# A change to a kernel

A Trainium2 kernel in raw Bass. Each change is traced through the code before it is run; then its result is given, and at the end why.

## The inputs

From the reference program:

~~~python
kernel_name = 'mk_seq_preln_d1_jaxref_r8_1d0f19'
_drawn_inputs = setup_inputs
def setup_inputs(seed: int=0):
    np.random.seed(seed)
    _w = jnp.asarray
    def _L0_attn_setup():
        import jax, jax.numpy as jnp
        import numpy as np
        B, T, D, H = (2, 256, 128, 16)
        DH = D // H
        ROPE_BASE = 10000.0
        def _rope(Xh, cos, sin):
            x0 = Xh[..., 0::2]
            x1 = Xh[..., 1::2]
            r0 = cos * x0 - sin * x1
            r1 = sin * x0 + cos * x1
            return jnp.stack((r0, r1), axis=-1).reshape(Xh.shape)
        key = jax.random.key(seed)
        ks = jax.random.split(key, 5)
        s = 1.0 / np.sqrt(D)
        return {'X': jax.random.normal(ks[0], (B, T, D), dtype=jnp.float32), 'W_q': jax.random.normal(ks[1], (D, D), dtype=jnp.float32) * s, 'W_k': jax.random.normal(ks[2], (D, D), dtype=jnp.float32) * s, 'W_v': jax.random.normal(ks[3], (D, D), dtype=jnp.float32) * s, 'W_o': jax.random.normal(ks[4], (D, D), dtype=jnp.float32) * s}
    _L0_attn_in = _L0_attn_setup()
    def _L0_ffn_setup():
        import jax, jax.numpy as jnp
        import numpy as np
        DIM = 128
        HIDDEN = 384
        SCALE = 1.0 / 127.0
        def _dequant(w_int, dtype):
            return w_int.astype(dtype) * jnp.asarray(SCALE, dtype)
        key = jax.random.key(seed)
        k_x, k_g, k_u, k_d = jax.random.split(key, 4)
        x = jax.random.normal(k_x, (4, 256, DIM), dtype=jnp.float32)
        w_gate = jax.random.randint(k_g, (HIDDEN, DIM), -127, 128, dtype=jnp.int32)
        w_up = jax.random.randint(k_u, (HIDDEN, DIM), -127, 128, dtype=jnp.int32)
        w_down = jax.random.randint(k_d, (DIM, HIDDEN), -127, 128, dtype=jnp.int32)
        return {'x': x, 'w_gate': w_gate, 'w_up': w_up, 'w_down': w_down}
    _L0_ffn_in = _L0_ffn_setup()
    _d = {'L0_attn_X': _L0_attn_in['X'], 'L0_attn_W_q': _L0_attn_in['W_q'], 'L0_attn_W_k': _L0_attn_in['W_k'], 'L0_attn_W_v': _L0_attn_in['W_v'], 'L0_attn_W_o': _L0_attn_in['W_o'], 'L0_ffn_w_gate': _L0_ffn_in['w_gate'], 'L0_ffn_w_up': _L0_ffn_in['w_up'], 'L0_ffn_w_down': _L0_ffn_in['w_down']}
    _x0 = _d['L0_attn_X']
    _d['L0_attn_X'] = jax.random.normal(jax.random.fold_in(jax.random.key(seed), 1), (4, 512, 128), dtype=_x0.dtype)
    del _x0
    return _d
def setup_inputs(seed=0):
    import zlib
    import numpy as np
    out = dict(_drawn_inputs(seed))
    spreads = {}
    factors = {}
    for name, (base, spread) in spreads.items():
        noise = np.random.default_rng([zlib.crc32(name.encode()), seed]).standard_normal(out[name].shape)
        drawn = base * np.exp(spread * noise) if base else spread * noise
        out[name] = jnp.asarray(drawn.astype(out[name].dtype))
    for name, factor in factors.items():
        out[name] = (out[name] * factor).astype(out[name].dtype)
    return out
~~~

## The kernel

This version passes the check below.

~~~python
from contextlib import ExitStack
import concourse.bass as bass
from concourse import mybir
B, T, D = 4, 512, 128
H, DH = 16, 8
P = 128
NB = T // P
HID = 384
NC = HID // P
UH = 4
G = H // UH
EPS = 1e-5
SCALE = float(DH) ** -0.5
W_SCALE = 1.0 / 127.0
MASKED = -1e30
Q_PART = [0, 0, 0, 1, 1, 2]
K_PART = [0, 1, 2, 0, 1, 0]
TERMS = len(Q_PART)
XR = TERMS * DH
MR = 3
NAT = [(3, a, 1) for a in range(4)] + [(2, a, 1) for a in range(4)] + [(1, 0, 2), (1, 2, 2), (0, 0, 4)]
STS = ([[(a, 0, 0)] for a in range(4)] + [[(a, 1, 0), (a, 3, 384)] for a in range(4)]
       + [[(2 * p, 2, 0), (2 * p + 1, 2, 256)] for p in range(2)])
PLACE = {(a, kb): (n, c) for n, pieces in enumerate(STS) for a, kb, c in pieces}
NN, NS = len(NAT), len(STS)
POS = 14
ST_AT = 4
PV_AT = {3: 0, 5: 1, 7: 3, 9: 2}
def layer_kernel(nc, X_d, WqT, WqsT, WkT, WksT, WvT, WoT, WgT, WuT, WdT, cos_d, sin_d, ident_d, mask_d, out_d):
    F32, BF16, I32 = mybir.dt.float32, mybir.dt.bfloat16, mybir.dt.int32
    ALU, ACT, AX = mybir.AluOpType, mybir.ActivationFunctionType, mybir.AxisListType
    x_v = X_d.rearrange("b (i p) d -> b p i d", p=P)
    out_v = out_d.rearrange("b (i p) d -> b p i d", p=P)
    q_scr = nc.dram_tensor("q_scr", [B, XR + MR, H, T], BF16, kind="Internal").ap()
    k_scr = nc.dram_tensor("k_scr", [B, XR, H, T], BF16, kind="Internal").ap()
    ctx = ExitStack()
    with ctx:
        def sb(name, shape, dt=F32):
            return ctx.enter_context(nc.sbuf_tensor(name, shape, dt))
        def sem(name):
            return ctx.enter_context(nc.semaphore(name))
        def bank(name):
            return ctx.enter_context(nc.psum_tensor(name, [P, T], F32))
        x_sb = sb("x_sb", [P, B * NB, D])
        w_proj = sb("w_proj", [P, 6, D])
        w_int = sb("w_int", [P, 3, HID], I32)
        w_ffn = sb("w_ffn", [P, 3, HID])
        cos, sin = sb("cos", [P, T]), sb("sin", [P, T])
        ident, ident16 = sb("ident", [P, P]), sb("ident16", [P, P], BF16)
        mask, mask16 = sb("mask", [P, P]), sb("mask16", [P, P], BF16)
        minus = sb("minus", [P, T], BF16)
        qx, kx = sb("qx", [P, H, T], BF16), sb("kx", [P, H, T], BF16)
        stats, mean_var, rstd = sb("stats", [P, NB, 6]), sb("mean_var", [P, NB, 2]), sb("rstd", [P, NB])
        stats2, mean_var2, rstd2 = sb("stats2", [P, NB, 6]), sb("mean_var2", [P, NB, 2]), sb("rstd2", [P, NB])
        power = sb("power", [P, NB])
        xn, xnT = sb("xn", [P, NB, D]), sb("xnT", [P, T])
        rot = sb("rot", [P, 4, T])
        rest = sb("rest", [P, 2, T])
        parts = sb("parts", [P, 2, 3, T], BF16)
        v_nat = sb("v_nat", [P, NB, D])
        v_aug = sb("v_aug", [P, NB, H, 32])
        m_row = sb("m_row", [P, UH * NB])
        m_rest = sb("m_rest", [P, UH * NB])
        m_parts = sb("m_parts", [P, 3, UH * NB], BF16)
        mT = sb("mT", [3 * UH * NB, P], BF16)
        pT = sb("pT", [P, 2, NS, T])
        o_sb = sb("o_sb", [P, 2, T])
        denom = sb("denom", [P, NB, 8])
        o_nat, oT = sb("o_nat", [P, NB, D]), sb("oT", [P, T])
        x2, xn2, xn2T = sb("x2", [P, NB, D]), sb("xn2", [P, NB, D]), sb("xn2T", [P, T])
        th, gated = sb("th", [P, T]), sb("gated", [P, T])
        hT = sb("hT", [P, NC, T])
        nat_b = [bank("nat0"), bank("nat1")]
        st_b = [bank("st0"), bank("st1")]
        o_b = [bank("o0"), bank("o1")]
        m_b = [bank("misc0"), bank("misc1")]
        x0_in, x_in, w_in, wi_in = sem("x0_in"), sem("x_in"), sem("w_in"), sem("wi_in")
        c_in, zero_w = sem("c_in"), sem("zero_w")
        ones_in, scr_q, scr_k = sem("ones_in"), sem("scr_q"), sem("scr_k")
        pair_in = [sem("pair0_in"), sem("pair1_in")]
        m_in = [sem("m_in0"), sem("m_in1")]
        stored = sem("stored")
        nat_done, st_done, pv_done, mt_done = sem("nat_done"), sem("st_done"), sem("pv_done"), sem("mt_done")
        xt_done, proj_done, ot_done, ont_done = sem("xt_done"), sem("proj_done"), sem("ot_done"), sem("ont_done")
        wo_done, x2t_done, gu_done, down_done = sem("wo_done"), sem("x2t_done"), sem("gu_done"), sem("down_done")
        max_done, rot_done, const_done = sem("max_done"), sem("rot_done"), sem("const_done")
        ln1, ln2, xn_done, xn2_done = sem("ln1"), sem("ln2"), sem("xn_done"), sem("xn2_done")
        denom_done, onat_done, x2_done = sem("denom_done"), sem("onat_done"), sem("x2_done")
        gated_done, h_done, y_done = sem("gated_done"), sem("h_done"), sem("y_done")
        exp_done, mtc_done, xtc_done, vc_done = sem("exp_done"), sem("mtc_done"), sem("xtc_done"), sem("vc_done")
        oc_done, ontc_done, x2tc_done, tanh_done = sem("oc_done"), sem("ontc_done"), sem("x2tc_done"), sem("tanh_done")
        clear_done, mp, mask_done = sem("clear_done"), sem("mp"), sem("mask_done")
        split, va_done, rs1_done, rs2_done = sem("split"), sem("va_done"), sem("rs1_done"), sem("rs2_done")
        MASKS = 5
        MP, SPLIT = 4, 5
        block = ctx.enter_context(nc.Block())
        @block.tensor
        def _(pe):
            def nat_step(u, g, i):
                j, a0, n = NAT[i]
                w = P * (j + 1)
                out = nat_b[(i + g * NN) % 2]
                pe.wait_ge(max_done, u * NN + i - 1) if not (isinstance(u, int) and u * NN + i < 2) else None
                o3 = out[:, 0:n * w].rearrange("p (a k) -> p a k", a=n)
                pe.matmul(o3[:, :, P * j:w], ident16[:, :],
                          mask16[:, :].unsqueeze(1).broadcast_to([P, n, P]) if n > 1 else mask16[:, :].unsqueeze(1),
                          start=True, stop=False, skip_group_check=True)
                for a in range(n):
                    h = UH * g + a0 + a
                    mm = pe.matmul(o3[:, a, :], qx[:, h, P * j:P * j + P], kx[:, h, 0:w],
                                   start=False, stop=True, skip_group_check=True)
                mm.then_inc(nat_done, 1)
            def st_step(u, b, g, i):
                if i == 0:
                    pe.wait_ge(m_in[g % 2], 16 * (G // 2 * b + g // 2 + 1))
                if not (isinstance(u, int) and u * NS + i < 2):
                    pe.wait_ge(exp_done, u * NS + i - 1)
                for a, kb, c in STS[i]:
                    h = UH * g + a
                    mm = pe.matmul(st_b[i % 2][:, c:c + T - P * kb], kx[:, h, P * kb:P * kb + P],
                                   qx[:, h, P * kb:T], start=True, stop=True)
                mm.then_inc(st_done, 1)
            def pv_step(u, g, kb, b, first):
                need = {0: 1, 1: 3, 3: 3, 2: 5}[kb]
                pe.wait_ge(mask_done, u * MASKS + need)
                if kb == 0 and g == 0:
                    pe.wait_ge(va_done, b + 1)
                if kb == 0 and g % 2 == 0 and not first:
                    pe.wait_ge(oc_done, 2 * b + g // 2 - 1)
                for a in range(UH):
                    n, c = PLACE[a, kb]
                    mm = pe.matmul(o_b[g // 2][32 * a:32 * a + 32, P * kb:T], v_aug[:, kb, UH * g + a, :],
                                   pT[:, g % 2, n, c:c + T - P * kb],
                                   start=(g % 2 == 0 and kb == 0), stop=(g % 2 == 1 and kb == 2),
                                   skip_group_check=True)
                if kb == 2:
                    mm.then_inc(pv_done, 1)
            def max_T(u):
                n = MP * (u + 1) if isinstance(u, int) else pe.to_reg(MP * (u + 1))
                pe.wait_ge(const_done, 1)
                pe.wait_ge(mp, n)
                pe.transpose(m_b[0][0:3 * UH * NB, 0:P // 2].bitcast(BF16),
                             m_parts[:, :, :].rearrange("p c m -> p (c m)"), ident16[:, :]).then_inc(mt_done, 1)
            def four_T(out, src, done):
                for i in range(NB):
                    mm = pe.transpose(out[:, P * i:P * i + P], src(i), ident[:, :])
                mm.then_inc(done, 1)
            def xn_T(b):
                pe.wait_ge(xn_done, b + 1)
                four_T(m_b[1], lambda i: xn[:, i, :], xt_done)
            def project(b, n):
                if n == 0:
                    pe.wait_ge(xtc_done, b + 1)
                if n < 4:
                    pe.matmul(m_b[n % 2][:, :], w_proj[:, n, :], xnT[:, :], start=True, stop=True).then_inc(proj_done, 1)
                else:
                    for i in range(NB):
                        mm = pe.matmul(m_b[0][:, P * i:P * i + P], xnT[:, P * i:P * i + P], w_proj[:, 4, :],
                                       start=True, stop=True)
                    mm.then_inc(proj_done, 1)
            def o_T(b, t):
                pe.wait_ge(oc_done, 2 * b + t + 1)
                four_T(m_b[1], lambda i: o_sb[:, t, P * i:P * i + P], ot_done)
            def on_T(b):
                pe.wait_ge(onat_done, 2 * b + 2)
                four_T(m_b[0], lambda i: o_nat[:, i, :], ont_done)
            def w_o(b):
                pe.wait_ge(ontc_done, b + 1)
                for i in range(NB):
                    mm = pe.matmul(m_b[1][:, P * i:P * i + P], oT[:, P * i:P * i + P], w_proj[:, 5, :],
                                   start=True, stop=True)
                mm.then_inc(wo_done, 1)
            def xn2_T(b):
                pe.wait_ge(xn2_done, b + 1)
                four_T(m_b[1], lambda i: xn2[:, i, :], x2t_done)
            def gate_up(b, c):
                if c == 0:
                    pe.wait_ge(x2tc_done, b + 1)
                else:
                    pe.wait_ge(h_done, NC * b + c)
                for n in range(2):
                    pe.matmul(m_b[n][:, :], w_ffn[:, n, P * c:P * c + P], xn2T[:, :],
                              start=True, stop=True).then_inc(gu_done, 1)
            def down(b):
                pe.wait_ge(h_done, NC * b + NC)
                for i in range(NB):
                    for c in range(NC):
                        mm = pe.matmul(m_b[0][:, P * i:P * i + P], hT[:, c, P * i:P * i + P],
                                       w_ffn[:, 2, P * c:P * c + P], start=(c == 0), stop=(c == NC - 1))
                mm.then_inc(down_done, 1)
            def body(b, first, last):
                for g in range(G):
                    u = b * G + g
                    for p in range(POS):
                        if p < NN and not (last and g == G - 1):
                            ng = (g + 1) % G
                            nb_ = b + 1 if g == G - 1 else b
                            if p == 0 and ng % 2 == 0:
                                pe.wait_ge(pair_in[ng // 2], 32 * (nb_ + 1))
                            nat_step(u + 1, ng, p)
                        if p in PV_AT and not (first and g == 0):
                            pv_step(u - 1, (g - 1) % G, PV_AT[p], b - 1 if g == 0 else b,
                                    first if g else False)
                        if p == 1:
                            if g == 0 and not first:
                                pe.wait_ge(mtc_done, u)
                                pe.wait_ge(y_done, b - 1)
                            if g == 1 and not last:
                                pe.wait_ge(rot_done, 4 * (b + 1) + 3)
                            if g == 1 and last:
                                pe.wait_ge(mtc_done, u)
                            if g == 2 and not last:
                                pe.wait_ge(vc_done, b + 2)
                            if g == 2 and last:
                                pe.wait_ge(ontc_done, b)
                            if g == 3 and not first:
                                pe.wait_ge(h_done, NC * (b - 1) + 2)
                            if g == 3 and first:
                                pe.wait_ge(mtc_done, u)
                            max_T(u)
                        if g == 0 and not last:
                            if p == 3:
                                if not first:
                                    pe.wait_ge(h_done, NC * (b - 1))
                                xn_T(b + 1)
                            if p == 5:
                                pe.wait_ge(mtc_done, u + 1)
                                project(b + 1, 0)
                            if p == 6:
                                project(b + 1, 1)
                            if p == 8:
                                pe.wait_ge(rot_done, 4 * (b + 1) + 1)
                                project(b + 1, 2)
                            if p == 9:
                                pe.wait_ge(rot_done, 4 * (b + 1) + 2)
                                project(b + 1, 3)
                        if g == 0 and not first and p == 12:
                            if last:
                                pe.wait_ge(h_done, NC * (b - 1))
                            else:
                                pe.wait_ge(rot_done, 4 * (b + 1) + 4)
                            o_T(b - 1, 0)
                        if g == 1 and not first:
                            if p == 3:
                                pe.wait_ge(onat_done, 2 * (b - 1) + 1)
                                o_T(b - 1, 1)
                            if p == 6:
                                pe.wait_ge(mtc_done, u + 1)
                                on_T(b - 1)
                            if p == 9:
                                w_o(b - 1)
                        if g == 1 and not last and p == 11:
                            if first:
                                pe.wait_ge(mtc_done, u + 1)
                            else:
                                pe.wait_ge(ontc_done, b)
                            project(b + 1, 4)
                        if g == 2 and not first:
                            if p == 4:
                                xn2_T(b - 1)
                            if p == 6:
                                pe.wait_ge(mtc_done, u + 1)
                                gate_up(b - 1, 0)
                            if p == 10:
                                gate_up(b - 1, 1)
                        if g == 3 and not first:
                            if p == 4:
                                pe.wait_ge(mtc_done, u + 1)
                                gate_up(b - 1, 2)
                            if p == 9:
                                down(b - 1)
                        if p >= ST_AT:
                            st_step(u, b, g, p - ST_AT)
            pe.wait_ge(const_done, 2)
            xn_T(0)
            pe.wait_ge(w_in, 16 * 6)
            project(0, 0)
            project(0, 1)
            pe.wait_ge(rot_done, 1)
            project(0, 2)
            pe.wait_ge(rot_done, 2)
            project(0, 3)
            pe.wait_ge(rot_done, 3)
            project(0, 4)
            pe.wait_ge(ones_in, 32)
            pe.wait_ge(pair_in[0], 32)
            for i in range(NN):
                nat_step(0, 0, i)
            pe.wait_ge(vc_done, 1)
            pe.wait_ge(rot_done, 4)
            pe.wait_ge(const_done, 3)
            body(0, True, False)
            with pe.Fori(1, B - 1) as b:
                body(b, False, False)
            body(B - 1, False, True)
            for kb in (0, 1, 3, 2):
                pv_step(B * G - 1, G - 1, kb, B - 1, False)
            pe.wait_ge(h_done, NC * (B - 1))
            o_T(B - 1, 0)
            pe.wait_ge(onat_done, 2 * B - 1)
            o_T(B - 1, 1)
            pe.wait_ge(y_done, B - 1)
            on_T(B - 1)
            w_o(B - 1)
            xn2_T(B - 1)
            for c in range(NC):
                gate_up(B - 1, c)
            down(B - 1)
        @block.vector
        def _(dve):
            def row_max(u, g, i):
                j, a0, n = NAT[i]
                w = P * (j + 1)
                dve.wait_ge(nat_done, u * NN + i + 1)
                if i == 0 and not (isinstance(u, int) and u == 0):
                    dve.wait_ge(mp, MP * u)
                dve.reduce_max(m_row[:, NB * a0 + j:NB * (a0 + n - 1) + j + 1:NB],
                               nat_b[(i + g * NN) % 2][:, 0:n * w].rearrange("p (a k) -> p a k", a=n),
                               AX.X).then_inc(max_done, 1)
            def moments(b, src, st, mv, step):
                for i in range(NB):
                    last = dve.bn_stats(st[:, i, :], src(i))
                last.then_inc(step, 1)
                n = 2 * b + 1 if isinstance(b, int) else dve.to_reg(2 * b + 1)
                dve.wait_ge(x0_in, 16)
                dve.wait_ge(step, n)
                for i in range(NB):
                    last = dve.bn_aggr(mv[:, i, :], st[:, i, :])
                last.then_inc(step, 1)
            def centre(b, src, mv, rs, dst, rstd_done, done):
                dve.wait_ge(rstd_done, 2 * b + 2)
                for i in range(NB):
                    last = dve.tensor_scalar(dst[:, i, :], src(i), mv[:, i, 0:1], rs[:, i:i + 1],
                                             ALU.subtract, ALU.mult)
                last.then_inc(done, 1)
            xs = x_sb[:, :, :].rearrange("p (b i) d -> p b i d", b=B)
            def moments1(b):
                moments(b, lambda i: xs[:, b, i, :], stats, mean_var, ln1)
            def centre1(b):
                if not (isinstance(b, int) and b == 0):
                    dve.wait_ge(xt_done, b)
                centre(b, lambda i: xs[:, b, i, :], mean_var, rstd, xn, rs1_done, xn_done)
            def moments2(b):
                moments(b, lambda i: x2[:, i, :], stats2, mean_var2, ln2)
            def centre2(b):
                centre(b, lambda i: x2[:, i, :], mean_var2, rstd2, xn2, rs2_done, xn2_done)
            def rotate(b, n):
                dve.wait_ge(proj_done, 5 * b + n + 1)
                if n % 2 == 0 and not (isinstance(b, int) and b == 0):
                    dve.wait_ge(split, SPLIT * (2 * (b - 1) + n // 2) + 1)
                dve.tensor_tensor(rot[:, n, :], m_b[n % 2][:, :], (cos if n % 2 == 0 else sin)[:, :],
                                  ALU.mult).then_inc(rot_done, 1)
            def normalise(b, t):
                dve.wait_ge(ot_done, 2 * b + t + 1)
                if t == 0 and not (isinstance(b, int) and b == 0):
                    dve.wait_ge(ont_done, b)
                o4 = m_b[1][:, :].rearrange("p (i a s e) -> p i a s e", i=NB, a=UH, s=2)
                dn = denom[:, :, :].rearrange("p i (a s) -> p i a s", s=2)
                dve.reciprocal(dn, o4[:, :, :, :, DH]).then_inc(denom_done, 1)
                dve.wait_ge(denom_done, 2 * b + t + 1)
                on = o_nat[:, :, :].rearrange("p i (t s a e) -> p i t s a e", t=2, s=2, a=UH)
                for s in range(2):
                    last = dve.tensor_tensor(on[:, :, t, s, :, :], o4[:, :, :, s, 0:DH],
                                             dn[:, :, :, s].unsqueeze(3).broadcast_to([P, NB, UH, DH]), ALU.mult)
                last.then_inc(onat_done, 1)
            def add_x(b):
                dve.wait_ge(wo_done, b + 1)
                if not (isinstance(b, int) and b == 0):
                    dve.wait_ge(stored, 16 * b)
                xs = x_sb[:, :, :].rearrange("p (b n) d -> p b (n d)", b=B)
                dve.tensor_tensor(x2[:, :, :].rearrange("p i d -> p (i d)"), m_b[1][:, :], xs[:, b, :],
                                  ALU.add).then_inc(x2_done, 1)
                dve.wait_ge(x2_done, b + 1)
            def hidden(b, c):
                dve.wait_ge(tanh_done, NC * b + c + 1)
                if not (isinstance(b, int) and b == 0) and c == 0:
                    dve.wait_ge(down_done, b)
                dve.scalar_tensor_tensor(gated[:, :], th[:, :], 1.0, m_b[0][:, :], ALU.add,
                                         ALU.mult).then_inc(gated_done, 1)
                dve.wait_ge(gated_done, NC * b + c + 1)
                dve.wait_ge(gu_done, 2 * (NC * b + c) + 2)
                dve.scalar_tensor_tensor(hT[:, c, :], gated[:, :], 0.5, m_b[1][:, :], ALU.mult,
                                         ALU.mult).then_inc(h_done, 1)
            def add_y(b):
                dve.wait_ge(down_done, b + 1)
                x2f = x2[:, :, :].rearrange("p i d -> p (i d)")
                dve.tensor_tensor(x2f, m_b[0][:, :], x2f, ALU.add).then_inc(y_done, 1)
            def body(b, first, last):
                for g in range(G):
                    u = b * G + g
                    for p in range(POS):
                        if p < NN and not (last and g == G - 1):
                            row_max(u + 1, (g + 1) % G, p)
                        if g == 0 and not last:
                            if p == 0:
                                moments1(b + 1)
                            if p == 2:
                                centre1(b + 1)
                            if p in (5, 6, 8, 9):
                                rotate(b + 1, (5, 6, 8, 9).index(p))
                        if g == 0 and p == 12 and not first:
                            normalise(b - 1, 0)
                        if g == 1 and not first:
                            if p == 3:
                                normalise(b - 1, 1)
                            if p == 9:
                                add_x(b - 1)
                                moments2(b - 1)
                        if g == 2 and not first and p == 3:
                            centre2(b - 1)
                        if g == 2 and not first and p in (6, 10):
                            hidden(b - 1, (6, 10).index(p))
                        if g == 3 and not first:
                            if p == 4:
                                hidden(b - 1, 2)
                            if p == 9:
                                add_y(b - 1)
            dve.wait_ge(x0_in, 16)
            moments1(0)
            centre1(0)
            dve.wait_ge(c_in, 64)
            dve.tensor_copy(ident16[:, :], ident[:, :]).then_inc(const_done, 1)
            dve.tensor_copy(mask16[:, :], mask[:, :]).then_inc(const_done, 1)
            for n in range(4):
                rotate(0, n)
            dve.wait_ge(wi_in, 16 * 3)
            dve.tensor_scalar(w_ffn[:, :, :], w_int[:, :, :], W_SCALE, None, ALU.mult).then_inc(const_done, 1)
            dve.wait_ge(x_in, 16 * (B - 1))
            for i in range(NN):
                row_max(0, 0, i)
            body(0, True, False)
            with dve.Fori(1, B - 1) as b:
                body(b, False, False)
            body(B - 1, False, True)
            normalise(B - 1, 0)
            normalise(B - 1, 1)
            add_x(B - 1)
            moments2(B - 1)
            centre2(B - 1)
            for c in range(NC):
                hidden(B - 1, c)
            add_y(B - 1)
        @block.scalar
        def _(act):
            def exp_step(u, g, i):
                act.wait_ge(st_done, u * NS + i + 1)
                if i == 0 and not (isinstance(u, int) and u < 2):
                    act.wait_ge(pv_done, u - 1)
                w = 512
                act.activation(pT[:, g % 2, i, 0:w], st_b[i % 2][:, 0:w], ACT.Exp, scale=SCALE).then_inc(exp_done, 1)
            def copy_out(dst, src, wait, n, done):
                act.wait_ge(wait, n)
                act.activation(dst, src, ACT.Copy).then_inc(done, 1)
            def max_rows(u, b, g):
                if not (isinstance(u, int) and u == 0):
                    act.wait_ge(m_in[(g - 1) % 2], 16 * (G // 2 * b + (g + 1) // 2))
                copy_out(mT[:, :], m_b[0][0:3 * UH * NB, 0:P // 2].bitcast(BF16), mt_done, u + 1, mtc_done)
            def xn_T(b):
                if not (isinstance(b, int) and b == 0):
                    act.wait_ge(proj_done, 5 * b)
                copy_out(xnT[:, :], m_b[1][:, :], xt_done, b + 1, xtc_done)
            def v_copy(b):
                if not (isinstance(b, int) and b == 0):
                    act.wait_ge(va_done, b)
                copy_out(v_nat[:, :, :].rearrange("p i d -> p (i d)"), m_b[0][:, :], proj_done, 5 * b + 5, vc_done)
            def o_copy(b, t):
                if not (isinstance(b, int) and b == 0):
                    act.wait_ge(ot_done, 2 * (b - 1) + t + 1)
                copy_out(o_sb[:, t, :], o_b[t][:, :], pv_done, G * b + 2 * t + 2, oc_done)
            def on_T(b):
                copy_out(oT[:, :], m_b[0][:, :], ont_done, b + 1, ontc_done)
            def xn2_T(b):
                copy_out(xn2T[:, :], m_b[1][:, :], x2t_done, b + 1, x2tc_done)
            def tanh(b, c):
                act.wait_ge(gu_done, 2 * (NC * b + c) + 1)
                if not (isinstance(b, int) and b == 0 and c == 0):
                    act.wait_ge(gated_done, NC * b + c)
                act.activation(th[:, :], m_b[0][:, :], ACT.Tanh, scale=0.5).then_inc(tanh_done, 1)
            def body(b, first, last):
                for g in range(G):
                    u = b * G + g
                    for p in range(POS):
                        if p == 0 and g == 3:
                            o_copy(b, 0)
                        if p == 1:
                            max_rows(u, b, g)
                        if g == 0 and not last and p == 3:
                            xn_T(b + 1)
                        if g == 0 and not first and p == 9:
                            o_copy(b - 1, 1)
                        if g == 1 and not first and p == 6:
                            on_T(b - 1)
                        if g == 1 and not last and p == 11:
                            v_copy(b + 1)
                        if g == 2 and not first:
                            if p == 4:
                                xn2_T(b - 1)
                            if p in (6, 10):
                                tanh(b - 1, (6, 10).index(p))
                        if g == 3 and not first and p == 4:
                            tanh(b - 1, 2)
                        if p >= ST_AT:
                            exp_step(u, g, p - ST_AT)
            xn_T(0)
            v_copy(0)
            body(0, True, False)
            with act.Fori(1, B - 1) as b:
                body(b, False, False)
            body(B - 1, False, True)
            o_copy(B - 1, 1)
            on_T(B - 1)
            xn2_T(B - 1)
            for c in range(NC):
                tanh(B - 1, c)
        @block.gpsimd
        def _(pool):
            def wait(signal, n):
                if not isinstance(n, int):
                    n = pool.to_reg(n)
                    pool.wait_ge(clear_done, 1)
                pool.wait_ge(signal, n)
            def split_max(u):
                wait(max_done, NN * (u + 1))
                if not (isinstance(u, int) and u == 0):
                    wait(mt_done, u)
                pool.tensor_copy(m_parts[:, 0, :], m_row[:, :]).then_inc(mp, 1)
                wait(mp, MP * u + 1)
                pool.tensor_tensor(m_rest[:, :], m_row[:, :], m_parts[:, 0, :], ALU.subtract).then_inc(mp, 1)
                wait(mp, MP * u + 2)
                pool.tensor_copy(m_parts[:, 1, :], m_rest[:, :]).then_inc(mp, 1)
                wait(mp, MP * u + 3)
                pool.tensor_tensor(m_parts[:, 2, :], m_rest[:, :], m_parts[:, 1, :], ALU.subtract).then_inc(mp, 1)
            def causal(u, g, n):
                lo, hi, cols, need = [(0, 4, [0], 4), (4, 8, [0, 384], 8), (8, 10, [0, 256], 10)][n]
                wait(exp_done, NS * u + need)
                for c in cols:
                    v = pT[:, g % 2, lo:hi, c:c + P]
                    pool.affine_select(out=v, in_=v, compare_op=ALU.is_ge, fill=0.0, base=0,
                                       pattern=[[0, hi - lo], [1, P]], channel_multiplier=-1).then_inc(mask_done, 1)
            def lay_values(b, first):
                wait(vc_done, b + 1)
                if not first:
                    wait(pv_done, G * b)
                va = v_aug[:, :, :, :].rearrange("p k (t s a) e -> p (k t) s a e", t=2, s=2)
                vn = v_nat[:, :, :].rearrange("p k (t s a e) -> p (k t) s a e", t=2, s=2, a=UH)
                for s in range(2):
                    last = pool.tensor_copy(va[:, :, s, :, 16 * s:16 * s + DH], vn[:, :, s, :, :])
                last.then_inc(va_done, 1)
            def split_rot(b, w):
                n = SPLIT * (2 * b + w)
                q = rest[:, w, :]
                wait(rot_done, 4 * b + 2 * w + 2)
                if not (isinstance(b, int) and b == 0):
                    wait((scr_q, scr_k)[w], 16 * TERMS * b)
                pool.tensor_tensor(q, rot[:, 2 * w, :], rot[:, 2 * w + 1, :], ALU.add).then_inc(split, 1)
                wait(split, n + 1)
                pool.tensor_copy(parts[:, w, 0, :], q).then_inc(split, 1)
                wait(split, n + 2)
                pool.tensor_tensor(q, q, parts[:, w, 0, :], ALU.subtract).then_inc(split, 1)
                wait(split, n + 3)
                pool.tensor_copy(parts[:, w, 1, :], q).then_inc(split, 1)
                wait(split, n + 4)
                pool.tensor_tensor(parts[:, w, 2, :], q, parts[:, w, 1, :], ALU.subtract).then_inc(split, 1)
            def root(b, mv, rs, step, done):
                wait(step, 2 * b + 2)
                pool.tensor_scalar(rs[:, :], mv[:, :, 1], EPS, None, ALU.add).then_inc(done, 1)
                wait(done, 2 * b + 1)
                pool.tensor_tensor(rs[:, :], rs[:, :], power[:, :], ALU.pow).then_inc(done, 1)
            def root1(b):
                if not (isinstance(b, int) and b == 0):
                    wait(xn_done, b)
                root(b, mean_var, rstd, ln1, rs1_done)
            def root2(b):
                root(b, mean_var2, rstd2, ln2, rs2_done)
            def body(b, first, last):
                for g in range(G):
                    u = b * G + g
                    if g == 0 and not last:
                        root1(b + 1)
                    if g == 2 and not first:
                        root2(b - 1)
                    causal(u, g, 0)
                    if not (last and g == G - 1):
                        split_max(u + 1)
                    if g == 1 and not last:
                        split_rot(b + 1, 1)
                    causal(u, g, 1)
                    causal(u, g, 2)
                    if g == 0:
                        lay_values(b, first)
                        if not last:
                            split_rot(b + 1, 0)
            pool.memset(minus[:, :], -1.0).then_inc(clear_done, 1)
            pool.memset(power[:, :], -0.5).then_inc(clear_done, 1)
            pool.memset(kx[:, :, :].rearrange("p h t -> p (h t)").bitcast(F32), 0.0).then_inc(clear_done, 1)
            pool.memset(qx[:, :, :].rearrange("p h t -> p (h t)").bitcast(F32), 0.0).then_inc(clear_done, 1)
            wait(clear_done, 4)
            root1(0)
            split_rot(0, 0)
            split_rot(0, 1)
            pool.memset(v_aug[:, :, :, :], 0.0).then_inc(clear_done, 1)
            wait(clear_done, 5)
            va = v_aug[:, :, :, :].rearrange("p k (t s a) e -> p (k t) s a e", t=2, s=2)
            for s in range(2):
                last = pool.memset(va[:, :, s, :, 16 * s + DH:16 * s + DH + 1], 1.0)
            last.then_inc(clear_done, 1)
            split_max(0)
            body(0, True, False)
            with pool.Fori(1, B - 1) as b:
                body(b, False, False)
            body(B - 1, False, True)
            root2(B - 1)
        @block.sync
        def _(sp):
            def scratch(b, w):
                sp.wait_ge(split, SPLIT * (2 * b + w + 1))
                scr, part, done = ((q_scr, Q_PART, scr_q), (k_scr, K_PART, scr_k))[w]
                for t in range(TERMS):
                    sp.dma_start(scr[b, DH * t:DH * t + DH].rearrange("i h c -> h i c"),
                                 parts[:, w, part[t], :]).then_inc(done, 16)
            def load_pair(b, t):
                if not (isinstance(b, int) and b == 0):
                    sp.wait_ge(st_done, NS * (G * (b - 1) + 2 * t + 2))
                sp.wait_ge(scr_q, 16 * TERMS * (b + 1))
                sp.wait_ge(scr_k, 16 * TERMS * (b + 1))
                sp.dma_start(qx[0:XR + MR, 8 * t:8 * t + 8, :], q_scr[b, :, 8 * t:8 * t + 8, :]).then_inc(pair_in[t], 16)
                sp.dma_start(kx[0:XR, 8 * t:8 * t + 8, :], k_scr[b, :, 8 * t:8 * t + 8, :]).then_inc(pair_in[t], 16)
            def max_rows(u, g):
                sp.wait_ge(mtc_done, u + 1)
                sp.dma_start(qx[XR:XR + MR, UH * g:UH * g + UH, :], mT[:, :]).then_inc(m_in[g % 2], 16)
            def store(b):
                sp.wait_ge(y_done, b + 1)
                sp.dma_start(out_v[b], x2[:, :, :]).then_inc(stored, 16)
            def body(b, first, last):
                for g in range(G):
                    max_rows(b * G + g, g)
                    if g == 0 and not first:
                        load_pair(b, 1)
                    if g == 1 and not last:
                        scratch(b + 1, 0)
                    if g == 2 and not last:
                        scratch(b + 1, 1)
                        load_pair(b + 1, 0)
                    if g == 3 and not first:
                        store(b - 1)
            sp.dma_start(x_sb[:, 0:NB, :], x_v[0]).then_inc(x0_in, 16)
            for dst, src in ((ident, ident_d), (mask, mask_d), (cos, cos_d), (sin, sin_d)):
                sp.dma_start(dst[:, :], src).then_inc(c_in, 16)
            for n, src in enumerate((WqT, WqsT, WkT, WksT, WvT, WoT)):
                sp.dma_start(w_proj[:, n, :], src).then_inc(w_in, 16)
            sp.dma_start(w_int[:, 0, :], WgT).then_inc(wi_in, 16)
            sp.dma_start(w_int[:, 1, :], WuT).then_inc(wi_in, 16)
            sp.dma_start(w_int[:, 2, :].rearrange("p (c d) -> p c d", c=NC),
                         WdT.rearrange("(c p) d -> p c d", p=P)).then_inc(wi_in, 16)
            for b in range(1, B):
                sp.dma_start(x_sb[:, NB * b:NB * b + NB, :], x_v[b]).then_inc(x_in, 16)
            sp.wait_ge(clear_done, 4)
            sp.dma_start(kx[XR:XR + MR, 0:8, :], minus[0:24, :]).then_inc(ones_in, 16)
            sp.dma_start(kx[XR:XR + MR, 8:16, :], minus[0:24, :]).then_inc(ones_in, 16)
            for b in range(B):
                sp.dma_start(q_scr[b, XR:XR + MR], qx[64:64 + MR, :, :]).then_inc(zero_w, 16)
            sp.wait_ge(zero_w, 16 * B)
            scratch(0, 0)
            scratch(0, 1)
            load_pair(0, 0)
            load_pair(0, 1)
            body(0, True, False)
            with sp.Fori(1, B - 1) as b:
                body(b, False, False)
            body(B - 1, False, True)
            store(B - 1)
            sp.wait_ge(stored, 16 * B)
def kernel(**inputs):
    import numpy as np
    import concourse.bacc as bacc
    from concourse import mybir as mb
    from concourse.bass_utils import run_bass_kernel_spmd as run
    def turned(name, order=None):
        w = np.asarray(inputs[name])
        return np.ascontiguousarray((w if order is None else w[order]).T)
    swap = np.arange(D) ^ 1
    arrays = {
        "x": np.ascontiguousarray(inputs["L0_attn_X"]),
        "wq": turned("L0_attn_W_q"), "wqs": turned("L0_attn_W_q", swap),
        "wk": turned("L0_attn_W_k"), "wks": turned("L0_attn_W_k", swap),
        "wv": turned("L0_attn_W_v"), "wo": turned("L0_attn_W_o"),
        "wg": turned("L0_ffn_w_gate"), "wu": turned("L0_ffn_w_up"), "wd": turned("L0_ffn_w_down"),
    }
    theta = np.float32(10000.0) ** (np.float32(-2.0) * np.arange(DH // 2, dtype=np.float32) / np.float32(DH))
    angle = np.arange(T, dtype=np.float32)[None, :] * theta.astype(np.float32)[:, None]
    row = (np.arange(D) % DH) // 2
    sign = np.where(np.arange(D) % 2 == 0, -1.0, 1.0).astype(np.float32)[:, None]
    arrays["cos"] = np.cos(angle)[row].astype(np.float32)
    arrays["sin"] = (np.sin(angle)[row] * sign).astype(np.float32)
    arrays["ident"] = np.eye(P, dtype=np.float32)
    arrays["mask"] = np.triu(np.full((P, P), MASKED, np.float32), 1)
    nc = bacc.Bacc("TRN2", target_bir_lowering=False, num_devices=1)
    args = [nc.dram_tensor(f"in_{n}", a.shape, mb.dt.from_np(a.dtype), kind="ExternalInput").ap()
            for n, a in arrays.items()]
    args.append(nc.dram_tensor("out_0", (B, T, D), mb.dt.float32, kind="ExternalOutput").ap())
    layer_kernel(nc, *args)
    r = run(nc, [{f"in_{n}": a for n, a in arrays.items()}], core_ids=[0])
    return r.results[0]["out_0"]
~~~

## The check

Each version is built for the chip and then run in the instruction-level simulator with its race detector on. The run must end, and the outputs must be finite and agree with the reference within bounds. A version can fail by a data race, a semaphore race, a deadlock, NaN or inf, wrong values, a read of memory that it has not written, or a refusal by the build. The simulator fills memory that was never written with NaN and refuses most reads of bytes that still belong to an earlier tile. The race detector takes semaphore waits and drains, with what follows from them, as order. Queue order serves between TensorE's matmuls and transposes, except in the row-tile case below; on another engine it does not order a compute instruction's write after an earlier compute instruction's read, whatever the distance. It also counts as data races, when nothing orders them, two engines on one PSUM bank and 32-partition quadrant, reads included; two matmuls from different row tiles of one tiling mode into one bank and quadrant; and two Pool instructions in which different Q7 cores both read or both write the same 16 partitions, the cores being counted from each operand's start partition. A wait on an engine's compute instruction covers its earlier compute instructions. Most reads of SBUF or PSUM bytes last written under another tensor's name are refused, padding included.

## Change 1, to the kernel above

~~~diff
--- before.py
+++ after.py
@@ -204,7 +204,6 @@
                         if p == 1:
                             if g == 0 and not first:
                                 pe.wait_ge(mtc_done, u)
-                                pe.wait_ge(y_done, b - 1)
                             if g == 1 and not last:
                                 pe.wait_ge(rot_done, 4 * (b + 1) + 3)
                             if g == 1 and last:
@@ -220,8 +219,6 @@
                             max_T(u)
                         if g == 0 and not last:
                             if p == 3:
-                                if not first:
-                                    pe.wait_ge(h_done, NC * (b - 1))
                                 xn_T(b + 1)
                             if p == 5:
                                 pe.wait_ge(mtc_done, u + 1)
@@ -352,8 +349,6 @@
                                   ALU.mult).then_inc(rot_done, 1)
             def normalise(b, t):
                 dve.wait_ge(ot_done, 2 * b + t + 1)
-                if t == 0 and not (isinstance(b, int) and b == 0):
-                    dve.wait_ge(ont_done, b)
                 o4 = m_b[1][:, :].rearrange("p (i a s e) -> p i a s e", i=NB, a=UH, s=2)
                 dn = denom[:, :, :].rearrange("p i (a s) -> p i a s", s=2)
                 dve.reciprocal(dn, o4[:, :, :, :, DH]).then_inc(denom_done, 1)
@@ -365,16 +360,12 @@
                 last.then_inc(onat_done, 1)
             def add_x(b):
                 dve.wait_ge(wo_done, b + 1)
-                if not (isinstance(b, int) and b == 0):
-                    dve.wait_ge(stored, 16 * b)
                 xs = x_sb[:, :, :].rearrange("p (b n) d -> p b (n d)", b=B)
                 dve.tensor_tensor(x2[:, :, :].rearrange("p i d -> p (i d)"), m_b[1][:, :], xs[:, b, :],
                                   ALU.add).then_inc(x2_done, 1)
                 dve.wait_ge(x2_done, b + 1)
             def hidden(b, c):
                 dve.wait_ge(tanh_done, NC * b + c + 1)
-                if not (isinstance(b, int) and b == 0) and c == 0:
-                    dve.wait_ge(down_done, b)
                 dve.scalar_tensor_tensor(gated[:, :], th[:, :], 1.0, m_b[0][:, :], ALU.add,
                                          ALU.mult).then_inc(gated_done, 1)
                 dve.wait_ge(gated_done, NC * b + c + 1)
@@ -464,8 +455,6 @@
                     act.wait_ge(va_done, b)
                 copy_out(v_nat[:, :, :].rearrange("p i d -> p (i d)"), m_b[0][:, :], proj_done, 5 * b + 5, vc_done)
             def o_copy(b, t):
-                if not (isinstance(b, int) and b == 0):
-                    act.wait_ge(ot_done, 2 * (b - 1) + t + 1)
                 copy_out(o_sb[:, t, :], o_b[t][:, :], pv_done, G * b + 2 * t + 2, oc_done)
             def on_T(b):
                 copy_out(oT[:, :], m_b[0][:, :], ont_done, b + 1, ontc_done)
@@ -473,8 +462,6 @@
                 copy_out(xn2T[:, :], m_b[1][:, :], x2t_done, b + 1, x2tc_done)
             def tanh(b, c):
                 act.wait_ge(gu_done, 2 * (NC * b + c) + 1)
-                if not (isinstance(b, int) and b == 0 and c == 0):
-                    act.wait_ge(gated_done, NC * b + c)
                 act.activation(th[:, :], m_b[0][:, :], ACT.Tanh, scale=0.5).then_inc(tanh_done, 1)
             def body(b, first, last):
                 for g in range(G):
@@ -631,6 +618,9 @@
             def store(b):
                 sp.wait_ge(y_done, b + 1)
                 sp.dma_start(out_v[b], x2[:, :, :]).then_inc(stored, 16)
+                n = 16 * (b + 1) if isinstance(b, int) else sp.to_reg(16 * (b + 1))
+                sp.wait_ge(zero_w, 16 * B)
+                sp.wait_ge(stored, n)
             def body(b, first, last):
                 for g in range(G):
                     max_rows(b * G + g, g)
@@ -669,7 +659,6 @@
                 body(b, False, False)
             body(B - 1, False, True)
             store(B - 1)
-            sp.wait_ge(stored, 16 * B)
 def kernel(**inputs):
     import numpy as np
     import concourse.bacc as bacc
~~~

### Trace

1. The diff, hunk by hunk.
 - PE, g=0 p=1: drops the `y_done` wait before `max_T(u)` writes `m_b[0]`.
 - PE, g=0 p=3: drops the `h_done` wait before `xn_T(b+1)` writes `m_b[1]`.
 - DVE `normalise`: drops the `ont_done` wait before writes of `denom` and `o_nat`.
 - DVE `add_x`: drops the wait `stored >= 16*b` before the write of `x2`.
 - DVE `hidden`: drops the `down_done` wait before `gated` and `hT` are written.
 - ACT `o_copy`: drops the `ot_done` wait before `o_sb[:, t]` is written.
 - ACT `tanh`: drops the `gated_done` wait before `th` is written.
 - SP `store`: adds, after the DMA, a register or integer `n`, a wait on `zero_w` and a wait `stored >= n`.
 - SP end: drops `sp.wait_ge(stored, 16 * B)`.

2. First PE hunk. Can `max_T(u)` at u = 4b overwrite `m_b[0]` while `add_y(b-2)` still reads it? `add_y(b-2)` is on the DVE in body b-1 at g=3, p=9. In the same group `row_max(u, 0, p)` runs for p = 0..10, since NN = 11. The p=10 one follows `add_y`. `max_T` waits `mp >= 4(u+1)`, and the Pool reaches that only after `wait(max_done, NN * (u + 1))`, which needs the p=10 reduction. A wait on that covers the earlier `add_y`. For b=3, u=12: max_done 143, whose last increment is that p=10 step in body 2, after `add_y(1)`. The removed wait was implied.

3. Second PE hunk. Does `xn_T(b+1)` overwrite `m_b[1]` before `hidden(b-2, 2)` has read it? PE itself ran `down(b-2)` in body b-1, g=3, p=9, and that starts with `pe.wait_ge(h_done, NC * b + NC)`, which for argument b-2 is NC*(b-1): exactly the removed value. For b=1 the removed threshold was 0. Covered by PE's own earlier wait.

4. `normalise(b, 0)`. The reader of the old `o_nat` is `on_T(b-1)`, on PE in body b at g=1, p=6. `normalise(b, 0)` still waits `ot_done >= 2b+1`, the increment of `o_T(b, 0)`, which PE issues in body b+1, g=0, p=12 (or in the tail). That is later than `on_T(b-1)` on the same engine, and the Trainium skill's tensor engine page has matmuls complete in program order. `denom` is written and read by the DVE, and its previous use sits behind the DVE's own chain: `onat_done` led to `on_T`, hence to this `ot_done`. No hole here.

5. `hidden(b, 0)`. The reader of `hT` is `down(b-1)`. `hidden` waits `tanh_done`, which follows `gu_done` of `gate_up(b, 0)`, issued after `down(b-1)` on PE. Moreover `add_y(b-1)` earlier on the DVE waits `down_done >= b`. Implied twice.

6. `o_copy(b, t)`. The reader of `o_sb[:, t]` is `o_T(b-1, t)`: body b, g=0 p=12 for t=0 and g=1 p=3 for t=1. `o_copy(b, 0)` waits `pv_done >= 4b+2`, raised by the kb=2 step of u = 4b+1, at body b, g=2, p=9. `o_copy(b, 1)` waits 4b+4, raised in body b+1, g=0, p=9 or in the tail. Both lie after the transposes on PE, so `pv_done` carries the order.

7. `tanh(b, c)`. The earlier reader of `th` is `hidden(b, c-1)`. For c>0 `gate_up(b, c)` has `pe.wait_ge(h_done, NC * b + c)` before its first matmul raises `gu_done`. For c=0 PE ran `down(b-1)` behind `h_done >= NC*b`. `tanh` waits that `gu_done`. Closed by these lines.

8. New SP lines. In the loop b=1 calls `store(0)`: n = 16; b=2 gives n = 32; then `store(2)` gives 48 and `store(3)` 64. Each DMA adds 16 and just one is in flight, so the wait is reached and exact. `zero_w` was already 64 before the first `scratch`, so that wait passes at once; the final wait for 64 now lives in `store(3)`. Blocking SP cannot close a cycle, because the DMA waits on nothing further. `to_reg` followed by another wait is the form `max_T` and `moments` use.

9. `add_x(b)` writes `x2`, which the DMA of `store(b-1)` reads. Middle trips: `store(b-1)` is issued in SP body b, g=3, and SP now waits for it. Next SP issues `max_rows(4(b+1), 0)`, which raises `m_in[0]` to 16*(2(b+1)+1). PE `st_step` in body b+1, g=0, i=0 waits exactly that count, and `w_o(b)` comes at g=1, p=9, so `wo_done` passes the order to `add_x(b)`. With b=1: `store(0)`, `m_in[0] >= 80`, then `add_x(1)`. With b=2: `store(1)` in body 2, `m_in[0] >= 112`, then `add_x(2)` in body 3. Both ordered.

10. Last trip: `store(2)` is issued in SP body 3 at g=3, after `max_rows(15, 3)`, since `max_rows` stands first in the group. What does SP issue afterwards that another engine waits for? Nothing: it issues only `store(3)`, which itself waits `y_done >= 4`. `add_x(3)` is in the DVE tail and waits `wo_done >= 4`. PE's tail is `pv_step`s, `o_T`, `on_T` with `y_done >= 3`, and `w_o(3)` with `ontc_done >= 4`; their waits are `mask_done`, `h_done`, `oc_done`, `onat_done`, `y_done` and `ontc_done`. None comes from SP after `store(2)`.

11. Could some other line carry `stored` to the DVE? After the diff only SP waits on `stored`. `y_done >= 3` orders `add_y(2)` before the store, not the store before `add_x(3)`. PE's last `m_in[1]` wait uses `max_rows(15, 3)`, issued before the store. So the DMA read of `x2` for batch 2 and the DVE write of `x2` for batch 3 have no order. The removed wait, 48 at b=3, was the sole link.

12. Ranking: all other removals are implied and nothing hangs. The unordered pair on `x2` in the tail exists on every schedule, since no wait path joins it, so the detector should report an SBUF data race even if the DMA happens to finish in time. The forecast is a data race between `store(2)` and `add_x(3)`.

Verdict before the run: it fails with a data race (chance of passing: 4 in 100).

### Result

The version failed with a data race.

~~~text
RaceCondition: Single-core race (core 0)
WRITE(x2) without proper synchronization with prior op READ(x2) that updates stored to 48, but this WRITE only waited on stored >= 32. The prior op is SDMA packets on HWDGE queue of SP (qSPDynamicHW) engines 0,1,2,3,4,5,6,7,8,9,10,11,12,13,14,15 (#105 on engine 0).
Prior Instruction I-3551 :  SP DMACopy wait:S[y_done]>=3 out=[dt.float32@out_0_set+131072:[[128, 128], [16384, 4], [1, 128]]] in=[dt.float32@x2_set:[[512, 128], [128, 4], [1, 128]]] queue=qSPDynamicHW mode=Copy oob_is_err=True cce_op=AluOpType.bypass single_packet=False ant_dge_precooked=True  update:S[stored]+=16
Current Instruction I-2283 : DVE TensorTensor wait:S[wo_done]>=4 out=[dt.float32@x2_set:[[512, 128], [1, 512]]] in=[dt.float32@misc1_set:[[512, 128], [1, 512]], dt.float32@x_sb_set+1536:[[2048, 128], [1, 512]]] op=AluOpType.add  update:S[x2_done]++1
~~~

## Trying a fix

Steps 10 and 11 found this fault: I-3551 is the DMA of `store(2)`, raising `stored` to 48, and I-2283 is `add_x(3)`, which knows only 32. The DVE tail needs that 48 before `add_x(B - 1)`; step 9's path orders the earlier calls.

~~~diff
--- before.py
+++ after.py
@@ -426,4 +426,5 @@
             normalise(B - 1, 0)
             normalise(B - 1, 1)
+            dve.wait_ge(stored, 16 * (B - 1))
             add_x(B - 1)
             moments2(B - 1)
~~~

The tail wait for 48 orders the read by `store(2)` before the write by `add_x(3)`. It cannot deadlock: that store needs `y_done >= 3`, raised by `add_y(2)` earlier on the DVE, and nothing from the DVE tail. The increment to 64 follows `y_done >= 4`, hence this wait, so the semaphore is safe. The remaining risk is a second fault later in the tail; its other dropped waits look implied. Chance of passing: 94 in 100.

The patched version passed the check.

The pass confirms that the tail wait closes the pair on `x2`; it was not run on a chip. This cures the fault rather than quieting the check, since `add_x(3)` now waits for a completion it truly needs. The change gives up one part: the DVE waits on `stored` again, once. No removal was tested alone.

## Why change 1 failed

A wait placed on the issuing engine orders another engine only through something the issuer signals afterwards; SP signals nothing of use here after `store(2)`. Before the change, `add_x` itself waited for 48 at b = 3. The Trainium skill's DMA page says that all data has landed only at the full completion count, and its architecture page calls unsynchronised concurrent access a hazard. A chip could store corrupted batch 2 rows.

The trace in hindsight. The forecast was right. Step 10 decided it, by listing what SP issues after `store(2)`, and step 11 closed the other routes for `stored`. The count of 143 in step 2, the `m_in[0]` counts of 80 and 112 in step 9 and the `pv_done` places in step 6 hold. The patched version passed with the other removed waits still absent, which agrees with steps 2 to 7, though it tests those removals together and not one by one. The trace named no second fault, and the run showed none.

To carry over. When a wait for a DMA's completion is moved from the engine that overwrites the buffer to the engine that issued the DMA, check for each trip, the last above all, that the issuing engine later signals something that the overwriting engine waits for, directly or through other engines, before its write.
